# A change to a kernel

A Trainium2 kernel in Tile for eight cores. Each change is traced through the code before it is run; then its result is given, and at the end why.

## The inputs

From the reference program:

~~~python
kernel_name = 'mk_prb_d2_jaxref_r8_26be14'
~~~

The reference program's inputs, by name, type and shape, before any split over the cores:

~~~text
L0_attn_x: bfloat16 [32, 256, 128]
L0_attn_Wq: bfloat16 [128, 128]
L0_attn_bq: bfloat16 [128]
L0_attn_Wk: bfloat16 [128, 128]
L0_attn_bk: bfloat16 [128]
L0_attn_Wv: bfloat16 [128, 128]
L0_attn_bv: bfloat16 [128]
L0_attn_Wo: bfloat16 [128, 128]
L0_attn_bo: bfloat16 [128]
L0_ffn_gate_w: bfloat16 [8, 128]
L0_ffn_wg: bfloat16 [8, 128, 176]
L0_ffn_wu: bfloat16 [8, 128, 176]
L0_ffn_wd: bfloat16 [8, 176, 128]
L0_ffn_swg: bfloat16 [128, 352]
L0_ffn_swu: bfloat16 [128, 352]
L0_ffn_swd: bfloat16 [352, 128]
L1_attn_Wq: bfloat16 [128, 128]
L1_attn_bq: bfloat16 [128]
L1_attn_Wk: bfloat16 [128, 128]
L1_attn_bk: bfloat16 [128]
L1_attn_Wv: bfloat16 [128, 128]
L1_attn_bv: bfloat16 [128]
L1_attn_Wu: bfloat16 [128, 128]
L1_attn_bu: bfloat16 [128]
L1_attn_Wo: bfloat16 [128, 128]
L1_attn_bo: bfloat16 [128]
L1_attn_scale: bfloat16 [128]
L1_ffn_w_router: bfloat16 [8, 128]
L1_ffn_w1: bfloat16 [8, 128, 512]
L1_ffn_b1: bfloat16 [8, 512]
L1_ffn_w2: bfloat16 [8, 512, 128]
L1_ffn_b2: bfloat16 [8, 128]
~~~

## The kernel

This version passes the check below. Lines that stand in the diff are not repeated here, as marked.

~~~python
import numpy as np
import concourse.tile as tile
import concourse.bass as bass
from concourse import mybir
AF = mybir.ActivationFunctionType
ALU = mybir.AluOpType
BF = mybir.dt.bfloat16
F32 = mybir.dt.float32
U32 = mybir.dt.uint32
PSUM = bass.MemoryType.PSUM
ENG = mybir.EngineType
def input_shard_spec():
    return {"L0_attn_x": (("core_a", "core_b", "hbm"), None, None)}
def kernel(tc, ins, outs):
    nc = tc.nc
    NI0, NI1 = 11, 32
    H = 512
# ... lines 18 to 24 stand in the diff
    def ff(name):
        return psf.tile([128, H], F32, name=name, tag="ff")
    def ff4(name):
# ... lines 28 to 33 stand in the diff
                          0.5 * (ii[:, None] <= ii[None, :]), np.tile(np.arange(8), (128, 1))], axis=1).astype(np.float32)
    tb = const.tile([128, 520], BF, name="tb")
    tab_d = nc.inline_tensor(tab, name="tab_d")
    nc.gpsimd.dma_start(out=tb[:, 0:128], in_=tab_d[:, 0:128])
    ident, bd8, bd16, tri, iota8 = tb[:, 0:128], tb[:, 128:256], tb[:, 256:384], tb[:, 384:512], tb[:, 512:520]
    xrows = ins["L0_attn_x"].rearrange("b s c -> (b s) c")
    x_sb = [const.tile([128, 4, 128], BF, name="x_sb%d" % h) for h in range(2)]
    for h in range(2):
        nc.sync.dma_start(out=x_sb[h][:].rearrange("p (b u) c -> p b (u c)", b=2), in_=xrows[h * H:(h + 1) * H, :].rearrange("(b p u) c -> p b (u c)", b=2, u=2))
    w0n = const.tile([128, 4, 128], BF, name="w0n")
    for j, n in enumerate(("Wk", "Wv", "Wq", "Wo")):
        nc.sync.dma_start(out=w0n[:, j, :], in_=ins["L0_attn_" + n][:, :])
    grw = const.tile([16, 128], BF, name="grw")
    nc.sync.dma_start(out=grw[0:8, :], in_=ins["L0_ffn_gate_w"][:, :])
    nc.sync.dma_start(out=grw[8:16, :], in_=ins["L1_ffn_w_router"][:, :])
    cb = const.tile([128, 5], F32, name="cb")
    kvb = const.tile([2, 2, 256], BF, name="kvb")
    nc.vector.memset(kvb[:, :, 0:128], 1.0)
    nc.vector.memset(kvb[:, :, 128:256], 0.0)
    def col(j, n):
        nc.gpsimd.dma_start(out=cb[:, j:j + 1], in_=ins[n][:].unsqueeze(1))
    def rowbc(name):
        t = const.tile([1, 4, 128], BF, name=name + "_r")
        nc.gpsimd.dma_start(out=t[:], in_=ins[name][:].unsqueeze(0).unsqueeze(0).broadcast_to([1, 4, 128]))
        return t
    col(0, "L0_attn_bq")
    nc.gpsimd.dma_start(out=kvb[0:1, :, 0:128], in_=ins["L0_attn_bk"][:].unsqueeze(0).unsqueeze(0).broadcast_to([1, 2, 128]))
    nc.gpsimd.dma_start(out=kvb[0:1, :, 128:256], in_=ins["L0_attn_bv"][:].unsqueeze(0).unsqueeze(0).broadcast_to([1, 2, 128]))
    bo0 = rowbc("L0_attn_bo")
    nc.gpsimd.dma_start(out=tb[:, 128:520], in_=tab_d[:, 128:520])
    col(1, "L1_attn_bq")
    col(2, "L1_attn_bk")
    col(3, "L1_attn_scale")
    swg = const.tile([128, 352], BF, name="swg")
    swu = const.tile([128, 352], BF, name="swu")
    swd = const.tile([128, 3, 128], BF, name="swd")
    wg = const.tile([128, 8 * 176], BF, name="wg")
    wu = const.tile([128, 8 * 176], BF, name="wu")
    wd = const.tile([128, NI0, 128], BF, name="wd")
    nc.sync.dma_start(out=swg[:], in_=ins["L0_ffn_swg"][:, :])
    nc.sync.dma_start(out=swu[:], in_=ins["L0_ffn_swu"][:, :])
    nc.sync.dma_start(out=swd[:, 0:2, :], in_=ins["L0_ffn_swd"][0:256, :].rearrange("(k p) h -> p k h", p=128))
    nc.sync.dma_start(out=swd[0:96, 2, :], in_=ins["L0_ffn_swd"][256:352, :])
    nc.sync.dma_start(out=wg[:].rearrange("c (e i) -> c e i", e=8), in_=ins["L0_ffn_wg"].rearrange("e c i -> c e i"))
    nc.sync.dma_start(out=wu[:].rearrange("c (e i) -> c e i", e=8), in_=ins["L0_ffn_wu"].rearrange("e c i -> c e i"))
    nc.sync.dma_start(out=wd[:], in_=ins["L0_ffn_wd"].rearrange("e (j i) h -> (e j) i h", i=NI0))
    w1n = const.tile([128, 5, 128], BF, name="w1n")
    for j, n in enumerate(("Wq", "Wk", "Wv", "Wu", "Wo")):
        nc.sync.dma_start(out=w1n[:, j, :], in_=ins["L1_attn_" + n][:, :])
    w1 = const.tile([128, 8 * 512], BF, name="w1")
    nc.sync.dma_start(out=w1[:].rearrange("c (e d) -> c e d", e=8), in_=ins["L1_ffn_w1"].rearrange("e c d -> c e d"))
    w2 = const.tile([128, NI1, 128], BF, name="w2")
    nc.sync.dma_start(out=w2[:], in_=ins["L1_ffn_w2"].rearrange("e (j i) c -> (e j) i c", i=NI1))
    bv1 = rowbc("L1_attn_bv")
    bo1 = rowbc("L1_attn_bo")
    bu1 = const.tile([1, 128], BF, name="bu1")
    nc.gpsimd.dma_start(out=bu1[:], in_=ins["L1_attn_bu"][:].unsqueeze(0))
    b1 = const.tile([128, NI1], BF, name="b1")
    nc.gpsimd.dma_start(out=b1[:], in_=ins["L1_ffn_b1"].rearrange("e (j i) -> (e j) i", i=NI1))
    b2 = const.tile([128, 128], BF, name="b2")
    nc.vector.memset(b2[:], 0.0)
    nc.gpsimd.dma_start(out=b2[:].rearrange("(e j) c -> e j c", j=16)[:, 0, :], in_=ins["L1_ffn_b2"][:, :])
    ones = const.tile([2, H], BF, name="ones")
    nc.vector.memset(ones[:], 1.0)
    eps_ln = const.tile([128, 1], F32, name="eps_ln")
    nc.vector.memset(eps_ln[:], 1e-5)
    expo = const.tile([128, 8], F32, name="expo")
    nc.vector.memset(expo[:, 0:4], -0.5)
# ... lines 102 to 189 stand in the diff
    nc.vector.bn_aggr(out=gmv[:], in_=gst[:])
    gc = work.tile([16, 128], F32, name="gc")
    nc.vector.tensor_scalar(out=gc[:], in0=grw[:], scalar1=gmv[:, 0:1], scalar2=None, op0=ALU.subtract)
# ... lines 193 to 341 stand in the diff
            mm(p[:, t, :], xmT[h][:, tl(t)], wv1, False, t == 3)
        tv = wk2.tile([128, 4, 128], BF, name="tv")
        nc.scalar.activation(tv[:], p[:], AF.Tanh, scale=0.5)
        v1 = work.tile([128, 4, 128], BF, name="v1_%d" % h)
        nc.vector.scalar_tensor_tensor(out=v1[:], in0=tv[:], scalar=1.0, in1=p[:], op0=ALU.add, op1=ALU.mult)
        yield
        p = at("up1")
        mm(p[:], bu1[:], ones[0:1, :], True, False)
        mm(p[:], wu1, xmT[h][:], False, True)
        tu = wk2.tile([128, H], BF, name="tu")
        nc.scalar.activation(tu[:], p[:], AF.Tanh, scale=0.5)
        u1 = work.tile([128, H], BF, name="u1_%d" % h)
        nc.vector.scalar_tensor_tensor(out=u1[:], in0=tu[:], scalar=1.0, in1=p[:], op0=ALU.add, op1=ALU.mult)
        yield "route"
        p = at("kTp", (128, 2, 128), BF)
        for b in range(2):
            nc.tensor.transpose(p[:, b, :], k1[:, tl(2 * b)], ident)
        kk = wk2.tile([128, 2, 128], BF, name="kk")
        nc.vector.tensor_copy(kk[:], p[:])
        yield
        p = at("sp", (128, 2, 128))
        for b in range(2):
            mm(p[:, b, :], kk[:, b, :], v1[:, 2 * b, :], True, True)
        s1 = wk2.tile([128, 2, 128], BF, name="s1")
        nc.vector.tensor_tensor(out=s1[:], in0=p[:], in1=bd16.unsqueeze(1).broadcast_to([128, 2, 128]), op=ALU.mult)
        yield
        en = [None] * 4
        def energy(t, g):
            p = at("ep", (128, 4, 128))
            mm(p[:], k1[:, tl(t)], qx[h][:, 4 * g:4 * g + 4, tl(t)], True, True)
            if g == 0:
                en[t] = wk2.tile([128, 8, 128], BF, name="en")
            nc.vector.tensor_tensor(out=en[t][:, 4 * g:4 * g + 4, :], in0=p[:], in1=tri.unsqueeze(1).broadcast_to([128, 4, 128]), op=ALU.mult)
        osb = work.tile([128, 4, 128], F32, name="osb%d" % h)
        ss = work.tile([128, 4], F32, name="ss%d" % h)
        def values(t):
            op = at("op", (128, 128))
            odd = t % 2 == 1
            if odd:
                mm(op[:], q1[:, tl(t)], s1[:, t // 2, :], True, False)
            for e in range(8):
                es = slice(16 * e, 16 * e + 16)
                mm(op[:, es], en[t][:, e, :], v1[:, t, es], not odd, (not odd) or e == 7)
            nc.vector.tensor_copy(osb[:, t, :], op[:])
            sq = hp.tile([128, 128], BF, name="sq")
            nc.scalar.activation(sq[:], op[:], AF.Square, accum_out=ss[:, t:t + 1])
# ... lines 388 to 400 stand in the diff
        yield
        yield
        yield
        nc.vector.tensor_scalar(out=ri[:], in0=ri[:], scalar1=1e-8, scalar2=None, op0=ALU.add)
        nc.vector.reciprocal(ri[:], ri[:])
        on = wk2.tile([128, 4, 128], BF, name="on")
# ... lines 407 to 443 stand in the diff
        every = work.tile([128, 8, H], BF, name="every%d" % h)
        with tc.collective(replica_groups=[list(range(8))], shared_outs=[every[:]], sems=1) as cc:
            (recv,) = cc.sems
            cc.remote_dma_broadcast_einops(every[:], ob[:].rearrange("p t c -> p (t c)"), remote_sem=recv, repeat="R p f -> S p R f")
            cc.wait_inc(recv, 16, acquire=[every[:]])
# ... lines 449 to 510 stand in the diff
~~~

## The check

Each version is built for the chip and then run in the instruction-level simulator with its race detector on. The run must end, and the outputs must be finite and agree with the reference within bounds. A version can fail by a data race, a semaphore race, a deadlock, NaN or inf, wrong values, a read of memory that it has not written, or a refusal by the build. The simulator fills memory that was never written with NaN and refuses most reads of bytes that still belong to an earlier tile. Tile gives a tile its slot at its first write; tiles of one tag take their slots in the order in which the code first writes them, while other ready work may be reordered; a deadlock over slots is found when the kernel is built.

## Change 1, to the kernel above

~~~diff
--- before.py
+++ after.py
@@ -18,7 +18,7 @@
     const = tc.alloc_tile_pool(name="const", bufs=1)
     work = tc.alloc_tile_pool(name="work", bufs=1)
     wk2 = tc.alloc_tile_pool(name="wk2", bufs=2)
-    hp = tc.alloc_tile_pool(name="hp", bufs=4)
+    hp = tc.alloc_tile_pool(name="hp", bufs=12)
     psy = tc.alloc_tile_pool(name="psy", bufs=1, space=PSUM)
     psf = tc.alloc_tile_pool(name="psf", bufs=4, space=PSUM)
     psa = tc.alloc_tile_pool(name="psa", bufs=2, space=PSUM)
@@ -28,6 +28,8 @@
         return psf.tile([128, H], BF, name=name, tag="ff")
     def at(name, shape=(128, H), dt=F32):
         return psa.tile(list(shape), dt, name=name, tag="at")
+    order = tc.manual_schedule(engines={ENG.Activation, ENG.PE, ENG.DVE, ENG.Pool})
+    order.__enter__()
     nc.scalar.preload_act_table_set("natural_log_exp_and_others")
     ii = np.arange(128)
     tab = np.concatenate([np.eye(128), ii[:, None] // 8 == ii[None, :] // 8, 0.5 * (ii[:, None] // 16 == ii[None, :] // 16),
@@ -102,88 +104,118 @@
     nc.vector.memset(expo[:, 4:8], 0.5)
     neg1 = const.tile([128, 1], F32, name="neg1")
     nc.vector.memset(neg1[:], -1.0)
-    y0, y1, x1, wb0, wb1, xnT, xmT = [None] * 2, [None] * 2, [None] * 2, [None] * 2, [None] * 2, [None] * 2, [None] * 2
-    xm_, q0, mo, lg0 = [None] * 2, [None] * 2, [None] * 2, [None] * 2
-    last_act = [None]
+    y0, y1, x1, wb1, xnT, xmT, q0 = ([None] * 2 for _ in range(7))
     def mm(out, lhsT, rhs, start, stop):
         nc.tensor.matmul(out, lhsT, rhs, start=start, stop=stop)
-    def st2(t, base=0):
-        o = base + (t // 2) * 256 + t % 2
+    def st2(t):
+        o = (t // 2) * 256 + t % 2
         return slice(o, o + 255, 2)
     def tl(t):
         return slice(t * 128, (t + 1) * 128)
-    def stats(src, mv, n=4):
-        st = wk2.tile([128, n, 6], F32, name="st")
-        for t in range(n):
+    def stats(src, mv):
+        st = wk2.tile([128, 4, 6], F32, name="st")
+        for t in range(4):
             nc.vector.bn_stats(out=st[:, t, :], in_=src[:, t, :])
-        for t in range(n):
+        for t in range(4):
             nc.vector.bn_aggr(out=mv[:, t, :], in_=st[:, t, :])
-    def normalise(src, xn, mv, rs, eng=nc.vector):
-        for t in range(4):
-            eng.tensor_scalar(out=xn[:, t, :], in0=src[:, t, :], scalar1=mv[:, t, 0:1], scalar2=rs[:, t:t + 1], op0=ALU.subtract, op1=ALU.mult)
-    def transpose4(src, name):
-        p = at(name, (128, H), BF)
+    def normalise(src, xn, mv, rs):
+        for t in range(4):
+            nc.vector.tensor_scalar(out=xn[:, t, :], in0=src[:, t, :], scalar1=mv[:, t, 0:1], scalar2=rs[:, t:t + 1], op0=ALU.subtract, op1=ALU.mult)
+    def transpose4(src, p):
         for t in range(4):
             nc.tensor.transpose(p[:, tl(t)], src[:, t, :], ident)
         return p
-    def router(lg, pre):
-        mx = wk2.tile([128, 4, 8], F32, name=pre + "mx")
-        ix = wk2.tile([128, 4, 8], U32, name=pre + "ix")
-        for t in range(4):
+    def route1(lg, pre, n):
+        mx = wk2.tile([128, n, 8], F32, name=pre + "mx")
+        ix = wk2.tile([128, n, 8], U32, name=pre + "ix")
+        for t in range(n):
             nc.vector.max(out=mx[:, t, :], in_=lg[:, t, :])
-        for t in range(4):
+        for t in range(n):
             nc.vector.max_index(out=ix[:, t, :], in_max=mx[:, t, :], in_values=lg[:, t, :])
-        d = wk2.tile([128, 4], F32, name=pre + "d")
+        d = wk2.tile([128, n], F32, name=pre + "d")
         nc.vector.tensor_tensor(out=d[:], in0=mx[:, :, 1], in1=mx[:, :, 0], op=ALU.subtract)
-        th = wk2.tile([128, 4], F32, name=pre + "th")
+        th = wk2.tile([128, n], F32, name=pre + "th")
         nc.scalar.activation(th[:], d[:], AF.Tanh, scale=0.5)
-        fx = wk2.tile([128, 4, 2], F32, name=pre + "fx")
+        fx = wk2.tile([128, n, 2], F32, name=pre + "fx")
         nc.vector.tensor_copy(fx[:], ix[:, :, 0:2])
-        oh = [wk2.tile([128, 4, 8], F32, name=pre + "oh%d" % k) for k in range(2)]
+        oh = wk2.tile([128, 2, n, 8], F32, name=pre + "oh")
         for k in range(2):
-            nc.vector.tensor_tensor(out=oh[k][:], in0=iota8.unsqueeze(1).broadcast_to([128, 4, 8]), in1=fx[:, :, k:k + 1].broadcast_to([128, 4, 8]), op=ALU.is_equal)
-        yield
-        w = wk2.tile([128, 2, 4], F32, name=pre + "w")
+            nc.vector.tensor_tensor(out=oh[:, k], in0=iota8.unsqueeze(1).broadcast_to([128, n, 8]), in1=fx[:, :, k:k + 1].broadcast_to([128, n, 8]), op=ALU.is_equal)
+        return th, oh
+    def route2(th, oh, pre, n):
+        w = wk2.tile([128, 2, n], F32, name=pre + "w")
         nc.vector.tensor_scalar(out=w[:, 0, :], in0=th[:], scalar1=-0.5, scalar2=0.5, op0=ALU.mult, op1=ALU.add)
         nc.vector.tensor_scalar(out=w[:, 1, :], in0=th[:], scalar1=0.5, scalar2=0.5, op0=ALU.mult, op1=ALU.add)
-        den = wk2.tile([128, 4], F32, name=pre + "den")
+        den = wk2.tile([128, n], F32, name=pre + "den")
         nc.vector.scalar_tensor_tensor(out=den[:], in0=w[:, 0, :], scalar=1e-20, in1=w[:, 1, :], op0=ALU.add, op1=ALU.add)
         nc.vector.reciprocal(den[:], den[:])
-        nc.vector.tensor_tensor(out=w[:], in0=w[:], in1=den[:].unsqueeze(1).broadcast_to([128, 2, 4]), op=ALU.mult)
-        ws = wk2.tile([128, 4, 8], F32, name=pre + "ws")
+        nc.vector.tensor_tensor(out=w[:], in0=w[:], in1=den[:].unsqueeze(1).broadcast_to([128, 2, n]), op=ALU.mult)
         for k in range(2):
-            nc.vector.tensor_tensor(out=oh[k][:], in0=oh[k][:], in1=w[:, k, :].unsqueeze(2).broadcast_to([128, 4, 8]), op=ALU.mult)
-        nc.vector.tensor_tensor(out=ws[:], in0=oh[0][:], in1=oh[1][:], op=ALU.add)
-        wr = wk2.tile([128, 4, 8, 16], BF, name=pre + "wr")
-        nc.vector.tensor_copy(wr[:].rearrange("p t e j -> p (t e) j"), ws[:].rearrange("p t e -> p (t e)").unsqueeze(2).broadcast_to([128, 32, 16]))
-        yield
+            nc.vector.tensor_tensor(out=oh[:, k], in0=oh[:, k], in1=w[:, k, :].unsqueeze(2).broadcast_to([128, n, 8]), op=ALU.mult)
+        ws = wk2.tile([128, n, 8], BF, name=pre + "ws")
+        nc.vector.tensor_tensor(out=ws[:], in0=oh[:, 0], in1=oh[:, 1], op=ALU.add)
+        wr = wk2.tile([128, n, 8, 16], BF, name=pre + "wr")
+        nc.vector.tensor_copy(wr[:].rearrange("p t e j -> p (t e) j"), ws[:].rearrange("p t e -> p (t e)").unsqueeze(2).broadcast_to([128, n * 8, 16]))
+        return wr
+    def route3(wr, pre, h=0):
         p = at(pre + "wbp")
         for t in range(4):
-            mm(p[:, tl(t)], wr[:, t, :, :].rearrange("p e j -> p (e j)"), ident, True, True)
+            mm(p[:, tl(t)], wr[:, 4 * h + t, :, :].rearrange("p e j -> p (e j)"), ident, True, True)
         wb = work.tile([128, H], BF, name=pre + "wb", bufs=2)
         nc.scalar.activation(wb[:], p[:], AF.Copy)
         return wb
     mv0 = [work.tile([128, 4, 2], F32, name="mv0_%d" % h) for h in range(2)]
     rs0 = [work.tile([128, 4], F32, name="rs0_%d" % h) for h in range(2)]
     xn = [work.tile([128, 4, 128], BF, name="xn%d" % h) for h in range(2)]
-    warm = ff("warm")
-    for _ in range(6):
-        mm(warm[:], ones[:, 0:128], ones[:], True, True)
+    y0[1] = psy.tile([128, 4, 128], F32, name="y0_1", tag="y1")
+    y0[0] = psy.tile([128, 4, 128], F32, name="y0_0", tag="y0")
+    def warm(n):
+        for _ in range(n):
+            mm(y0[1][:], ones[:, 0:128], ones[:], True, True)
+    warm(6)
+    w0 = const.tile([128, 512], BF, name="w0")
+    wkv0, wq0, wo0 = w0[:, 0:256], w0[:, 256:384], w0[:, 384:512]
+    p = at("w0T", (128, H), BF)
+    for j in range(3):
+        nc.tensor.transpose(p[:, tl(j)], w0n[:, j, :], ident)
+    warm(2)
     for h in range(2):
         stats(x_sb[h], mv0[h])
+    for h in range(2):
         nc.scalar.activation(rs0[h][:], mv0[h][:, :, 1], AF.Ln, bias=eps_ln[:])
         nc.scalar.activation(rs0[h][:], rs0[h][:], AF.Exp, scale=-0.5)
+        if h == 0:
+            nc.scalar.activation(w0[:, 0:384], p[:, 0:384], AF.Copy)
         normalise(x_sb[h], xn[h], mv0[h], rs0[h])
-    p = ff4("w0T")
-    for j in range(4):
-        nc.tensor.transpose(p[:, tl(j)], w0n[:, j, :], ident)
-    w0 = const.tile([128, 512], BF, name="w0")
-    nc.scalar.activation(w0[:], p[:], AF.Copy)
-    wkv0, wq0, wo0 = w0[:, 0:256], w0[:, 256:384], w0[:, 384:512]
+        xnT[h] = work.tile([128, H], BF, name="xnT%d" % h)
+        px = transpose4(xn[h], at("xnTp", (128, H), BF))
+        nc.vector.tensor_copy(xnT[h][:], px[:])
+        warm(1 - h)
+    qe, ke, kt, vt, qp, kvp = ([None] * 2 for _ in range(6))
+    nc.vector.tensor_scalar(out=cb[:, 4:5], in0=cb[:, 0:1], scalar1=1.0, scalar2=None, op0=ALU.add)
     for h in range(2):
-        p = transpose4(xn[h], "xnTp")
-        xnT[h] = work.tile([128, H], BF, name="xnT%d" % h)
-        nc.vector.tensor_copy(xnT[h][:], p[:])
+        take = ff if h == 0 else at
+        qe[h] = work.tile([128, H], BF, name="qe%d" % h)
+        ke[h] = work.tile([128, 4, 128], BF, name="ke%d" % h)
+        kt[h] = work.tile([128, 4, 128], BF, name="kt%d" % h)
+        vt[h] = work.tile([128, 4, 128], BF, name="vt%d" % h)
+        q0[h] = work.tile([128, H], BF, name="q0_%d" % h)
+        qp[h] = take("qp")
+        mm(qp[h][:], wq0, xnT[h][:], True, True)
+        nc.scalar.activation(qe[h][:], qp[h][:], AF.Exp, bias=cb[:, 0:1])
+        nc.vector.tensor_scalar(out=qe[h][:], in0=qe[h][:], scalar1=1.0, scalar2=None, op0=ALU.min)
+        nc.vector.scalar_tensor_tensor(out=q0[h][:], in0=qp[h][:], scalar=cb[:, 4:5], in1=qe[h][:], op0=ALU.add, op1=ALU.max)
+        for u in range(2):
+            kvp = take("kvp") if (h, u) != (1, 1) else ff("kvp")
+            us = slice(2 * u, 2 * u + 2)
+            mm(kvp[:], ones[:, 0:128], kvb[:], True, False)
+            for k in range(2):
+                mm(kvp[:, 256 * k:256 * k + 256], xnT[h][:, tl(2 * u + k)], wkv0, False, k == 1)
+            v3 = kvp[:].rearrange("p (t f) -> p t f", t=2)
+            nc.scalar.activation(ke[h][:, us, :], v3[:, :, 0:128], AF.Exp, bias=neg1[:])
+            nc.scalar.activation(vt[h][:, us, :], v3[:, :, 128:256], AF.Copy)
+            nc.vector.scalar_tensor_tensor(out=kt[h][:, us, :], in0=ke[h][:, us, :], scalar=1.0, in1=v3[:, :, 0:128], op0=ALU.min, op1=ALU.max)
+    nc.scalar.preload_act_table_set("silu_and_others")
     gst = work.tile([16, 6], F32, name="gst")
     gmv = work.tile([16, 2], F32, name="gmv")
     nc.vector.bn_stats(out=gst[:], in_=grw[:])
@@ -193,149 +225,125 @@
     ghl = work.tile([16, 2, 128], BF, name="ghl")
     nc.vector.tensor_copy(ghl[:, 0, :], gc[:])
     nc.vector.tensor_tensor(out=ghl[:, 1, :], in0=gc[:], in1=ghl[:, 0, :], op=ALU.subtract)
-    gps = at("gps", (128, 48), BF)
-    nc.tensor.transpose(gps[:, 0:16], ghl[:, 0, :], tb[0:16, 0:16])
-    nc.tensor.transpose(gps[:, 16:32], ghl[:, 1, :], tb[0:16, 0:16])
-    nc.tensor.transpose(gps[:, 32:48], grw[:], tb[0:16, 0:16])
     gT = const.tile([128, 48], BF, name="gT")
-    nc.vector.tensor_copy(gT[:], gps[:])
-    def front0(h):
-        qp = ff("qp")
-        mm(qp[:], wq0, xnT[h][:], True, True)
-        kvp = [ff("kvp%d" % u) for u in range(2)]
-        for u in range(2):
-            mm(kvp[u][:], ones[:, 0:128], kvb[:], True, False)
-            for k in range(2):
-                mm(kvp[u][:, 256 * k:256 * k + 256], xnT[h][:, tl(2 * u + k)], wkv0, False, k == 1)
-        qe = wk2.tile([128, H], BF, name="qe")
-        nc.scalar.activation(qe[:], qp[:], AF.Exp, bias=cb[:, 0:1])
-        ke = wk2.tile([128, 4, 128], BF, name="ke")
-        kt = work.tile([128, 4, 128], BF, name="kt%d" % h)
-        vt = work.tile([128, 4, 128], BF, name="vt%d" % h)
-        for u in range(2):
-            v3 = kvp[u][:].rearrange("p (t f) -> p t f", t=2)
-            last_act[0] = nc.scalar.activation(ke[:, 2 * u:2 * u + 2, :], v3[:, :, 0:128], AF.Exp, bias=neg1[:]).ins
-        nc.vector.tensor_scalar(out=qe[:], in0=qe[:], scalar1=1.0, scalar2=None, op0=ALU.min)
-        q0[h] = work.tile([128, H], BF, name="q0_%d" % h)
-        nc.vector.scalar_tensor_tensor(out=q0[h][:], in0=qp[:], scalar=cb[:, 4:5], in1=qe[:], op0=ALU.add, op1=ALU.max)
-        for u in range(2):
-            v3 = kvp[u][:].rearrange("p (t f) -> p t f", t=2)
-            us = slice(2 * u, 2 * u + 2)
-            nc.vector.scalar_tensor_tensor(out=kt[:, us, :], in0=ke[:, us, :], scalar=1.0, in1=v3[:, :, 0:128], op0=ALU.min, op1=ALU.max)
-            nc.scalar.activation(vt[:, us, :], v3[:, :, 128:256], AF.Copy)
-        p = transpose4(x_sb[h], "xTp")
-        xT = work.tile([128, H], BF, name="xT%d" % h)
-        nc.scalar.activation(xT[:], p[:], AF.Copy)
-        lp = at("lp", (128, 4, 8))
-        for t in range(4):
-            mm(lp[:, t, :], xT[:, tl(t)], gT[:, 0:8], True, False)
-            mm(lp[:, t, :], xT[:, tl(t)], gT[:, 16:24], False, True)
-        lg0[h] = work.tile([128, 4, 8], F32, name="lg0_%d" % h)
-        nc.vector.tensor_tensor(out=lg0[h][:], in0=lp[:], in1=rs0[h][:].unsqueeze(2).broadcast_to([128, 4, 8]), op=ALU.mult)
-        y0[h] = psy.tile([128, 4, 128], F32, name="y0_%d" % h, tag="y%d" % h)
+    lg0 = work.tile([128, 8, 8], F32, name="lg0")
+    xT = work.tile([128, 2, H], BF, name="xT")
+    qx = [const.tile([128, 8, H], BF, name="qx%d" % h) for h in range(2)]
+    nc.gpsimd.memset(qx[0][:], 0.0)
+    w1T = const.tile([128, 512], BF, name="w1T")
+    wq1, wk1, wv1, wu1 = (w1T[:, tl(j)] for j in range(4))
+    wo1 = const.tile([128, 128], BF, name="wo1")
+    wb0 = [None] * 2
+    def gate():
+        for h in range(2):
+            px = transpose4(x_sb[h], at("xTp", (128, H), BF))
+            nc.vector.tensor_copy(xT[:, h, :], px[:])
+        yield
+        gps = at("gps", (128, 48), BF)
+        nc.tensor.transpose(gps[:, 0:16], ghl[:, 0, :], tb[0:16, 0:16])
+        nc.tensor.transpose(gps[:, 16:32], ghl[:, 1, :], tb[0:16, 0:16])
+        nc.tensor.transpose(gps[:, 32:48], grw[:], tb[0:16, 0:16])
+        nc.vector.tensor_copy(gT[:], gps[:])
+        yield
+        lp = at("lp", (128, 8, 8))
+        for t in range(8):
+            c = xT[:, t // 4, tl(t % 4)]
+            mm(lp[:, t, :], c, gT[:, 0:8], True, False)
+            mm(lp[:, t, :], c, gT[:, 16:24], False, True)
+        for h in range(2):
+            nc.vector.tensor_tensor(out=lg0[:, 4 * h:4 * h + 4, :], in0=lp[:, 4 * h:4 * h + 4, :], in1=rs0[h][:].unsqueeze(2).broadcast_to([128, 4, 8]), op=ALU.mult)
+        th, oh = route1(lg0, "r0", 8)
+        yield
+        wr = route2(th, oh, "r0", 8)
+        yield
+        for h in range(2):
+            wb0[h] = route3(wr, "r0", h)
+        yield
+    def open0(h):
         mm(y0[h][:], ident, x_sb[h][:], True, False)
         mm(y0[h][:], ones[0:1, 0:128], bo0[:], False, False)
-        return kt, vt
-    def attn0(h, kt, vt):
+    def attn0(h):
         p = at("kvT", (128, 2, 128))
         for b in range(2):
             for u in range(2):
-                mm(p[:, b, :], vt[:, 2 * b + u, :], kt[:, 2 * b + u, :], u == 0, u == 1)
+                mm(p[:, b, :], vt[h][:, 2 * b + u, :], kt[h][:, 2 * b + u, :], u == 0, u == 1)
         kvm = wk2.tile([128, 2, 128], BF, name="kvm")
         nc.vector.tensor_tensor(out=kvm[:], in0=p[:], in1=bd8.unsqueeze(1).broadcast_to([128, 2, 128]), op=ALU.mult)
-        r = router(lg0[h], "r0")
-        next(r)
         yield
         p = at("mp", (128, 2, 128))
         for b in range(2):
             mm(p[:, b, :], kvm[:, b, :], wo0, True, True)
         mo = wk2.tile([128, 2, 128], BF, name="mo")
         nc.scalar.activation(mo[:], p[:], AF.Copy)
-        next(r)
-        yield
-        try:
-            next(r)
-        except StopIteration as e:
-            wb0[h] = e.value
+        yield
         for t in range(4):
             mm(y0[h][:, t, :], q0[h][:, tl(t)], mo[:, t // 2, :], False, False)
         yield
-    def ffn0(h, pool_share):
-        seq = [11, 12, 13] + list(range(NI0))
-        pend = []
-        def down(last):
-            i, m, hh, w = pend.pop(0)
-            for t in range(4):
-                mm(y0[h][:, t, :], hh[0:m, tl(t)], w, False, last and t == 3)
-        for n, i in enumerate(seq):
-            if i < NI0:
-                m = 128
-                lw, uw, dw = wg[:, i::NI0], wu[:, i::NI0], wd[:, i, :]
-            else:
-                k = i - NI0
-                m = 128 if k < 2 else 96
-                lw, uw, dw = swg[:, k * 128:k * 128 + m], swu[:, k * 128:k * 128 + m], swd[0:m, k, :]
-            gp, up = ff("gp"), ff("up")
-            mm(gp[0:m, :], lw, xnT[h][:], True, True)
-            mm(up[0:m, :], uw, xnT[h][:], True, True)
-            sg = hp.tile([128, H], BF, name="sg")
-            last_act[0] = nc.scalar.activation(sg[0:m, :], gp[0:m, :], AF.Silu).ins
-            hu = hp.tile([128, H], BF, name="hu")
-            nc.vector.tensor_tensor(out=hu[0:m, :], in0=up[0:m, :], in1=sg[0:m, :], op=ALU.mult)
-            if i < NI0:
-                hh = hp.tile([128, H], BF, name="hh")
-                eng = nc.gpsimd if (i * pool_share) % 8 < pool_share else nc.vector
-                eng.tensor_tensor(out=hh[:], in0=hu[:], in1=wb0[h][:], op=ALU.mult)
-            else:
-                hh = hu
-            if len(pend) == 2:
-                down(False)
-            pend.append((i, m, hh, dw))
-            yield
-        down(False)
-        yield
-        down(True)
-        yield
-    def elu(w, b, h, name):
-        p = at(name + "p")
-        mm(p[:], w, xmT[h][:], True, True)
-        e = wk2.tile([128, H], BF, name=name + "e")
-        last_act[0] = nc.scalar.activation(e[:], p[:], AF.Exp, bias=b).ins
-        nc.vector.tensor_scalar(out=e[:], in0=e[:], scalar1=1.0, scalar2=-1.0, op0=ALU.min, op1=ALU.add)
-        o = work.tile([128, H], BF, name=name + "%d" % h)
-        nc.vector.scalar_tensor_tensor(out=o[:], in0=p[:], scalar=b, in1=e[:], op0=ALU.add, op1=ALU.max)
-        return o
+    def weights0():
+        p = at("woT0", (128, 128), BF)
+        nc.tensor.transpose(p[:], w0n[:, 3, :], ident)
+        nc.scalar.activation(wo0, p[:], AF.Copy)
+        yield
+    def weights1():
+        p = at("w1T", (128, H), BF)
+        transpose4(w1n, p)
+        nc.scalar.activation(w1T[:], p[:], AF.Copy)
+        yield
+        p = at("woT", (128, 128), BF)
+        nc.tensor.transpose(p[:], w1n[:, 4, :], ident)
+        nc.vector.tensor_scalar(out=wo1[:], in0=p[:], scalar1=cb[:, 3:4], scalar2=0.5, op0=ALU.mult, op1=ALU.mult)
+        yield
     def attn1(h):
         x1[h] = work.tile([128, 4, 128], F32, name="x1_%d" % h)
         nc.scalar.activation(x1[h][:], y0[h][:], AF.Copy)
         mv = work.tile([128, 4, 2], F32, name="mv1_%d" % h)
         rs = work.tile([128, 4], F32, name="rs1_%d" % h)
+        yield
         stats(x1[h], mv)
         nc.vector.tensor_scalar(out=rs[:], in0=mv[:, :, 1], scalar1=1e-5, scalar2=None, op0=ALU.add)
         nc.gpsimd.tensor_tensor(out=rs[:], in0=rs[:], in1=expo[:, 0:4], op=ALU.pow)
+        y1[h] = psy.tile([128, 4, 128], F32, name="y1_%d" % h, tag="y%d" % h)
+        mm(y1[h][:], ones[0:1, 0:128], bo1[:], True, False)
         yield
         yield
         xm = work.tile([128, 4, 128], BF, name="xm%d" % h)
         normalise(x1[h], xm, mv, rs)
         yield
-        p = transpose4(xm, "xmTp")
+        p = transpose4(xm, at("xmTp", (128, H), BF))
         xmT[h] = work.tile([128, H], BF, name="xmT%d" % h)
-        nc.vector.tensor_copy(xmT[h][:].rearrange("c (b p u) -> c b u p", b=2, u=2), p[:].rearrange("c (b u p) -> c b u p", b=2, u=2))
-        yield
-        y1[h] = psy.tile([128, 4, 128], F32, name="y1_%d" % h, tag="y%d" % h)
-        mm(y1[h][:], ones[0:1, 0:128], bo1[:], True, False)
-        yield "norm"
-        q1 = elu(wq1, cb[:, 1:2], h, "q1")
-        for e in range(8):
-            nc.sync.dma_start(out=qx[h][16 * e:16 * e + 16, e, :], in_=q1[16 * e:16 * e + 16, :])
-        k1 = elu(wk1, cb[:, 2:3], h, "k1")
-        yield "exp"
+        xo, xi = xmT[h][:].rearrange("c (b p u) -> c b u p", b=2, u=2), p[:].rearrange("c (b u p) -> c b u p", b=2, u=2)
+        if h == 0:
+            nc.scalar.activation(xo, xi, AF.Copy)
+        else:
+            nc.vector.tensor_copy(xo, xi)
+        yield
         lp = at("lp1", (128, 4, 8))
         for t in range(4):
             mm(lp[:, t, :], xmT[h][:, tl(t)], gT[:, 40:48], True, True)
         lg = wk2.tile([128, 4, 8], F32, name="lg1")
         nc.vector.tensor_copy(lg[:], lp[:])
-        wb1[h] = yield from router(lg, "r1")
+        th, oh = route1(lg, "r1", 4)
+        yield
+        pq = [at("qk%d" % j) for j in range(2)]
+        for j, w in enumerate((wq1, wk1)):
+            mm(pq[j][:], w, xmT[h][:], True, True)
+        wr = route2(th, oh, "r1", 4)
+        yield
+        nc.scalar.preload_act_table_set("exp_and_others")
+        ee = [wk2.tile([128, H], BF, name="ee%d" % j) for j in range(2)]
+        for j in range(2):
+            nc.scalar.activation(ee[j][:], pq[j][:], AF.Exp, bias=cb[:, 1 + j:2 + j])
+        nc.scalar.preload_act_table_set("gelu_and_others" if h else "silu_and_others")
+        qk = [work.tile([128, H], BF, name="qk%d_%d" % (j, h)) for j in range(2)]
+        for j in range(2):
+            nc.vector.tensor_scalar(out=ee[j][:], in0=ee[j][:], scalar1=1.0, scalar2=-1.0, op0=ALU.min, op1=ALU.add)
+            nc.vector.scalar_tensor_tensor(out=qk[j][:], in0=pq[j][:], scalar=cb[:, 1 + j:2 + j], in1=ee[j][:], op0=ALU.add, op1=ALU.max)
+            if j == 0:
+                for e in range(8):
+                    nc.sync.dma_start(out=qx[h][16 * e:16 * e + 16, e, :], in_=qk[0][16 * e:16 * e + 16, :])
+        q1, k1 = qk
+        yield
+        wb1[h] = route3(wr, "r1")
         p = at("vp", (128, 4, 128))
         mm(p[:], ones[0:1, 0:128], bv1[:], True, False)
         for t in range(4):
@@ -388,13 +396,13 @@
         for t in range(4):
             energy(t, 0)
             yield
+            if t > 0:
+                values(t - 1)
             energy(t, 1)
             yield
-            if t > 0:
-                values(t - 1)
-                yield
         yield
         values(3)
+        yield
         ri = work.tile([128, 4], F32, name="ri%d" % h)
         nc.vector.tensor_scalar(out=ri[:], in0=ss[:], scalar1=1.0 / 128.0, scalar2=None, op0=ALU.mult)
         nc.gpsimd.tensor_tensor(out=ri[:], in0=ri[:], in1=expo[:, 4:8], op=ALU.pow)
@@ -407,37 +415,54 @@
         for t in range(4):
             nc.vector.tensor_scalar(out=on[:, t, :], in0=osb[:, t, :], scalar1=ri[:, t:t + 1], scalar2=None, op0=ALU.mult)
         yield
-        p = transpose4(on, "otp")
+        p = transpose4(on, at("otp", (128, H), BF))
         g1 = wk2.tile([128, H], BF, name="g1")
         nc.vector.tensor_tensor(out=g1[:], in0=p[:], in1=u1[:], op=ALU.mult)
         yield
-        yield "pre"
         for t in range(4):
             mm(y1[h][:, t, :], wb1[h][:, st2(t)], b2[:], False, False)
-        for t in range(4):
             mm(y1[h][:, t, :], g1[:, st2(t)], wo1[:], False, False)
         yield
-    def ffn1(h, pool_share):
-        pend = []
-        def down(last):
-            i, hh = pend.pop(0)
+    def chunk0(h, n):
+        i = n - 3
+        if i >= 0:
+            m = 128
+            lw, uw, dw = wg[:, i::NI0], wu[:, i::NI0], wd[:, i, :]
+        else:
+            m = 128 if n < 2 else 96
+            lw, uw, dw = swg[:, n * 128:n * 128 + m], swu[:, n * 128:n * 128 + m], swd[0:m, n, :]
+        gp, up = ff("gp"), ff("up")
+        mm(gp[0:m, :], lw, xnT[h][:], True, True)
+        mm(up[0:m, :], uw, xnT[h][:], True, True)
+        sg = hp.tile([128, H], BF, name="sg")
+        nc.scalar.activation(sg[0:m, :], gp[0:m, :], AF.Silu)
+        hu = hp.tile([128, H], BF, name="hu")
+        if i >= 0:
+            nc.vector.tensor_tensor(out=hu[:], in0=up[:], in1=sg[:], op=ALU.mult)
+            hh = hp.tile([128, H], BF, name="hh")
+            eng = nc.vector if i >= NI0 - 2 or (h == 0 and i % 3 == 1) else nc.gpsimd
+            eng.tensor_tensor(out=hh[:], in0=hu[:], in1=wb0[h][:], op=ALU.mult)
+        else:
+            us = hp.tile([128, H], BF, name="us")
+            nc.scalar.activation(us[0:m, :], up[0:m, :], AF.Copy)
+            nc.gpsimd.tensor_tensor(out=hu[0:m, :], in0=us[0:m, :], in1=sg[0:m, :], op=ALU.mult)
+            hh = hu
+        def down():
             for t in range(4):
-                mm(y1[h][:, t, :], hh[:, st2(t)], w2[:, i, :], False, last and t == 3)
-        for i in range(NI1):
-            up = ff("up2")
-            mm(up[:], w1[:, i::NI1], xmT[h][:], True, True)
-            sg = hp.tile([128, H], BF, name="sg")
-            last_act[0] = nc.scalar.activation(sg[:], up[:], AF.Gelu, bias=b1[:, i:i + 1]).ins
-            hh = hp.tile([128, H], BF, name="hh")
-            eng = nc.gpsimd if (i * pool_share) % 8 < pool_share else nc.vector
-            eng.tensor_tensor(out=hh[:], in0=sg[:], in1=wb1[h][:], op=ALU.mult)
-            if len(pend) == 2:
-                down(False)
-            pend.append((i, hh))
-            yield
-        down(False)
-        down(True)
-        yield
+                mm(y0[h][:, t, :], hh[0:m, tl(t)], dw, False, n == 13 and t == 3)
+        return down
+    def chunk1(h, i):
+        up = ff("up2")
+        mm(up[:], w1[:, i::NI1], xmT[h][:], True, True)
+        sg = hp.tile([128, H], BF, name="sg")
+        nc.scalar.activation(sg[:], up[:], AF.Gelu, bias=b1[:, i:i + 1])
+        hh = hp.tile([128, H], BF, name="hh")
+        eng = nc.gpsimd if i % 2 == 0 and i < NI1 - 2 else nc.vector
+        eng.tensor_tensor(out=hh[:], in0=sg[:], in1=wb1[h][:], op=ALU.mult)
+        def down():
+            for t in range(4):
+                mm(y1[h][:, t, :], hh[:, st2(t)], w2[:, i, :], False, i == NI1 - 1 and t == 3)
+        return down
     def finish(h):
         ob = work.tile([128, 4, 128], BF, name="ob%d" % h)
         nc.vector.tensor_tensor(out=ob[:], in0=y1[h][:], in1=x1[h][:], op=ALU.add)
@@ -449,62 +474,37 @@
         orows = outs[0].rearrange("b s c -> (b s) c").rearrange("(r h b p u) c -> h b p r (u c)", r=8, h=2, b=2, u=2)
         for b in range(2):
             nc.sync.dma_start(out=orows[h, b], in_=every[:, :, 256 * b:256 * b + 256])
-    def run(gen, mark=None):
-        for m in gen:
-            if mark is not None and m == mark:
-                return
-    def adv(gen, n):
-        for _ in range(n):
-            next(gen)
-    nc.vector.tensor_scalar(out=cb[:, 4:5], in0=cb[:, 0:1], scalar1=1.0, scalar2=None, op0=ALU.add)
-    kv_a = front0(0)
-    kv_b = front0(1)
-    qx = [const.tile([128, 8, H], BF, name="qx%d" % h) for h in range(2)]
-    for h in range(2):
-        nc.gpsimd.memset(qx[h][:], 0.0)
+    def late(h):
+        finish(h)
+        yield
+    def gelus():
+        nc.scalar.preload_act_table_set("gelu_and_others")
+        nc.gpsimd.memset(qx[1][:], 0.0)
+        yield
+    main = [(chunk0, h, n) for h in range(2) for n in range(14)] + [(chunk1, h, i) for h in range(2) for i in range(NI1)]
+    lag = [3] * 28 + [6] * 64
     a0, a1 = attn1(0), attn1(1)
-    w1T = const.tile([128, 512], BF, name="w1T")
-    wq1, wk1, wv1, wu1 = (w1T[:, tl(j)] for j in range(4))
-    wo1 = const.tile([128, 128], BF, name="wo1")
-    with tc.issue_after(last_act[0]):
-        nc.scalar.preload_act_table_set("silu_and_others")
-        run(attn0(0, *kv_a))
-        run(ffn0(0, 4))
-        run(attn0(1, *kv_b))
-        p = at("w1T", (128, H), BF)
-        for j in range(4):
-            nc.tensor.transpose(p[:, tl(j)], w1n[:, j, :], ident)
-        nc.scalar.activation(w1T[:], p[:], AF.Copy)
-        p = at("woT", (128, 128), BF)
-        nc.tensor.transpose(p[:], w1n[:, 4, :], ident)
-        nc.vector.tensor_scalar(out=wo1[:], in0=p[:], scalar1=cb[:, 3:4], scalar2=0.5, op0=ALU.mult, op1=ALU.mult)
-        run(a0, "norm")
-        f = ffn0(1, 8)
-        adv(f, 8)
-    with tc.issue_after(last_act[0]):
-        run(a0, "exp")
-    kexp = last_act[0]
-    run(a0, "route")
-    with tc.issue_after(kexp):
-        run(f)
-    run(a1, "norm")
-    g = ffn1(0, 3)
-    with tc.issue_after(last_act[0]):
-        adv(g, 10)
-    with tc.issue_after(last_act[0]):
-        run(a1, "exp")
-    kexp = last_act[0]
-    run(a1, "route")
-    with tc.issue_after(kexp):
-        adv(g, 10)
-        run(a0)
-        run(g)
-    finish(0)
-    g = ffn1(1, 2)
-    with tc.issue_after(last_act[0]):
-        adv(g, 14)
-        run(a1)
-        run(g)
+    gt = gate()
+    next(gt)
+    next(weights0())
+    next(gt)
+    open0(0)
+    open0(1)
+    side = [(0, 3, gt), (3, 6, attn0(0)), (6, 9, attn0(1)), (9, 11, weights1()), (17, 27, a0), (27, 32, a0),
+            (31, 41, a1), (41, 60, a0), (60, 92, a1), (66, 67, late(0))]
+    pend = []
+    for n, (f, h, i) in enumerate(main):
+        if n == 28:
+            next(gelus())
+        pend.append(f(h, i))
+        for first, last, g in side:
+            if first <= n < last:
+                next(g, None)
+        while len(pend) > lag[n]:
+            pend.pop(0)()
+    for d in pend:
+        d()
     finish(1)
+    order.__exit__(None, None, None)
     for p in (psa, psf, psy, hp, wk2, work, const):
         p.release()
~~~

### Trace

1. Hunks in order.
- `hp` goes from 4 to 12 buffers.
- `tc.manual_schedule` over Activation, PE, DVE and Pool is entered near the top and left after `finish(1)`.
- The front is rewritten: weight transposes, `stats`, q/k/v for both halves, with `ff` and `at` banks and `y0[1]` and `y0[0]` allocated early (tags "y1" and "y0") and used by `warm`.
- The router is split into `route1/2/3`; the gate becomes a generator over 8 row tiles.
- `attn1` gets new yields; `values(t - 1)` moves between the two `energy` calls.
- `ffn0`/`ffn1` become `chunk0`/`chunk1`, each returning a `down` closure.
- The driver becomes one loop over 92 chunks with `side` windows, a `pend` list and `lag`; all `issue_after` blocks go.

2. Space. `hp` now holds sg, hu, hh, us at 1 KiB x 12 and sq at 256 B x 12: about 51 KiB. `const` sums to about 56 KiB (qx 16, w1 and w2 16, wg/wu/wd 8.25), `work` to about 58 KiB (every 16, the q/k/v tiles 10), `wk2` to about 31 KiB. That is near 196 KiB against roughly 208 usable, a margin of some 12 KiB. PSUM is 2 + 4 + 2 = 8 banks, which is all of them and no more.

3. Front. Does an `at` slot run short? w0T takes one, the first xnTp the other. The second xnTp needs w0T's slot, and w0T's reader `nc.scalar.activation(w0[:, 0:384], ...)` is issued in trip h=0, earlier. The h=0 pass then takes three `ff` banks, and h=1 takes two `at` and the fourth `ff`. Each is read directly after its writes, so every release is earlier in code than the next first write. `ones` is memset before `warm(6)` names it, so no unwritten read there.

4. Columns 384:512 of `w0` (`wo0`) are no longer filled by the front copy. `next(weights0())` writes them before the loop, and `attn0` reads them first at n=4. Closed by that call.

5. Gate. Two `next(gt)` calls run before the loop; trips n=0, 1, 2 do the logits, `route2` and `route3`. `wb0[h]` is therefore set at n=2, while the first chunk that reads it (i=0) is built at n=3. The order holds by one trip.

6. New operands. Pool's `hu` product reads `us` and `sg`, both SBUF, because ACT first copies `up` out of PSUM; Pool cannot touch PSUM, and does not here. The `hu` product on DVE has one PSUM input, `up`. Legal.

7. First half of layer 0. `pend` with `lag` 3: at n=3 the list holds 0..3, so chunk 0's `down` is issued. In general chunk k's `down` is issued at the end of trip k+3. `open0` opened y0[0], and `attn0(0)` adds to it at n=5. Chunk 13, the last of h=0, issues its `down` at the end of n=16. `a0` starts at n=17 with `activation(x1[h][:], y0[h][:], AF.Copy)`. All contributions precede that read, and at n=18 y1[0] takes tag "y0" after y0[0]'s last accessor. This window fits exactly.

8. Second half: does the same hold for `a1`, which starts at n=31? Chunks 14..27 belong to h=1. At n=27 the list is 24..27, `lag[27]` is 3, so 24 is popped and 25, 26, 27 remain. From n=28 `lag` is 6:
- n=28: length 4, no pop.
- n=29: length 5, no pop.
- n=30: length 6, no pop.
- n=31: length 7; after the side work, 25 is popped.
- n=32: 26 is popped after the side work.
- n=33: 27 is popped after the side work.

The raised lag thus stalls the last three downs of y0[1] for three trips.

9. Against that, `(31, 41, a1)` calls `next(a1)` at n=31 inside the `side` loop, before the `while`. The first segment of `attn1(1)` copies y0[1] to x1[1]. At that point chunks 25, 26, 27 (routed pieces i=8, 9, 10) have not been added, and the accumulation's stop matmul has not been issued. Tile tracks dependencies from code order, so this read is tied to the earlier writes only. On its own that would be a short copy of y0[1].

10. Trip n=32 goes further. The second segment of `a1` runs
`y1[h] = psy.tile(..., tag="y%d" % h)` and `mm(y1[h][:], ones[0:1, 0:128], bo1[:], True, False)`.
Tag "y1" has `bufs=1`, and y0[1] has that slot. The first write of y1[1] must wait for y0[1]'s release, and a release depends on all accessors of the tile. Those include the matmuls `mm(y0[h][:, t, :], hh[0:m, tl(t)], dw, ...)` of chunk 26 (end of n=32) and chunk 27 (end of n=33).

11. Can PE issue those downs first? All of them are on `nc.tensor`, and ENG.PE is among the engines of `manual_schedule`, so their order is the code's. The y1[1] matmul stands ahead of chunk 26's and 27's downs on PE, yet its slot is freed only by them. That is a cycle on one engine. Only if the manual order were not binding could the scheduler lift the downs past it, and then the short copy of step 9 would remain.

12. Remaining places, briefly.
- `en`: `energy(t, 0)` takes a buffer when en[t-2] was read by `values(t-2)` in the preceding t, so two buffers do.
- The pair `pq` keeps both `at` slots over one yield, a0's between n=22 and n=23. No other window is open there: `weights1` ended at n=10, and `chunk0` uses only `ff` banks.
- `qx[1]` is memset by `gelus()` at n=28, ahead of a1's DMAs.

No fault here is met before n=32 in the build order.

13. Weighing. The short copy at n=31 is a second fault, but the slot cycle at n=32 prevents the program from being scheduled at all, since a slot deadlock is detected while the kernel is built. The forecast is a deadlock over the single "y1" PSUM slot, with the short copy of y0[1] as what would remain if it were somehow scheduled.

Verdict before the run: it deadlocks (chance of passing: 3 in 100).

### Result

The version deadlocked.

~~~text
concourse.bass_interp.DeadlockException: Deadlock detected!
Tile y1_1_1030 (needed by I-1031, InstMatmult from kernel.py::109) is waiting for a slot of tag 'y1' of pool 'psy' (bufs=1); all of that tag's slots are held by y0_1_194.
If the tiles on a line above must be live at the same time, raise bufs= for their tag or give some of them another tag.
Core 0, ins I-1032, InstMatmult from kernel.py::109 deadlocked waiting for instruction I-1031, InstMatmult from kernel.py::109 to start in instruction I-1032
Core 0, ins I-1033, InstMatmult from kernel.py::109 deadlocked waiting for instruction I-1032, InstMatmult from kernel.py::109 to start in instruction I-1033
Core 0, ins I-1039, InstActivation from kernel.py::458 deadlocked waiting for instruction I-1037, InstMatmult from kernel.py::109 to complete in instruction I-1039
Core 0, ins I-1041, InstTensorTensor from kernel.py::461 deadlocked waiting for instruction I-1039, InstActivation from /o
~~~

## Trying a fix

Steps 8 to 11 found this: `y1_1_1030`, first written by I-1031, waits for the one 'y1' slot that `y0_1_194` holds through chunk 26's and 27's later downs. Deferring `lag = 6` to trip 31 drains 25 to 27 before both the copy and the write.

~~~diff
--- before.py
+++ after.py
@@ -483,5 +483,5 @@
         yield
     main = [(chunk0, h, n) for h in range(2) for n in range(14)] + [(chunk1, h, i) for h in range(2) for i in range(NI1)]
-    lag = [3] * 28 + [6] * 64
+    lag = [3] * 31 + [6] * 61
     a0, a1 = attn1(0), attn1(1)
     gt = gate()
~~~

Trips 28, 29 and 30 now pop chunks 25, 26 and 27, so y0[1] is complete before the copy at n=31 and free for y1[1] at n=32. The list still has 92 entries. Chunk 59's down still issues at n=65, before `late(0)` at n=66, and at most seven `hh` tiles are pending against 12 buffers. The remaining risk is the roughly 12 KiB SBUF margin, or a fault hidden behind the deadlock in the unrun later trips. Chance of passing: 88 in 100.

The patched version passed the check.

The run confirms that the build now orders every instruction and that the outputs agree; it does not test the copy at n=31 apart from the slot wait, and the patched version was not run on a chip. The patch cures the fault. Only the downs of chunks 25, 26 and 27 move earlier. Chunk 28's down still comes at n=34, so no `chunk1` lag is lost. Draining `pend` at `if n == 28:` would be another place.

## Why change 1 failed

The deciding rule is that a slot is released only after every accessor of its tile, while PE keeps code order under `manual_schedule`. It comes from the code and the message. A second rule decides the copy at n=31: a read waits only for writes that precede it in the code, so downs issued after it are missing from x1[1].

Before the change, `run(f)` drained `ffn0(1, 8)` before `run(a1, "norm")`, which protected both the copy and the reuse of `tag="y%d"`.

On a chip. The build stops while the instructions are being ordered, so no program exists and nothing reaches a chip.

The trace in hindsight. The forecast was right. Steps 8, 10 and 11 decided it, and their trips and chunk numbers recount correctly.

Step 12 is false on one place: "a0's between n=22 and n=23". The segments of `a0` run the x1 copy at n=17, `lp1` at n=22, the `pq` matmuls at n=23 and their reads at n=24, so both `at` slots are held between n=23 and n=24. Its conclusion stands, as no other side window is open there. Step 1 is false on a detail as well: `warm` writes only `y0[1]`, while `y0[0]` is named early but first written by `open0(0)`. Nothing in the forecast rests on it.

The result settles step 11's doubt: the manual order binds PE. The second fault, step 9's short copy of y0[1] at n=31, never showed in a run; the patched version lacks it, since chunk 27's down comes at n=30.

To carry over. When deferred closures are drained by list length and the permitted lag grows partway, run the trips around the change by hand. Where one engine keeps code order and issues both, every deferred accumulate into a bufs=1 PSUM tile must be issued before the first write of the tile that reuses its slot. Whatever the order, it must also stand in the code before the read that needs the full sum.
